# A change to a kernel

A Trainium2 kernel in raw Bass. Each change is traced through the code before it is run; then its result is given, and at the end why.

## The inputs

From the reference program:

~~~python
kernel_name = 'mk_gnn_resnorm_d2_gnn_r32_424d79'
~~~

The reference program's inputs, by name, type and shape:

~~~text
x: float32 [3125, 128]
src: int32 [100000]
dst: int32 [100000]
edge_type_9: int32 [100000]
L0_gnn_W_msg: float32 [128, 128]
L0_gnn_b_msg: float32 [128]
L0_gnn_edge_embed: float32 [9, 128]
L0_gnn_W_ih: float32 [384, 128]
L0_gnn_W_hh: float32 [384, 128]
L0_gnn_b_ih: float32 [384]
L0_gnn_b_hh: float32 [384]
L1_gnn_w_self1: float32 [128, 256]
L1_gnn_w_neigh1: float32 [128, 256]
L1_gnn_b1: float32 [256]
L1_gnn_w_self2: float32 [256, 128]
L1_gnn_w_neigh2: float32 [256, 128]
L1_gnn_b2: float32 [128]
~~~

## The kernel

This version passes the check below. Parts that the changes do not touch are left out, as marked.

~~~python
import concourse.bass as bass
from concourse import mybir
from contextlib import ExitStack
N, E, F, H2, NTYPE = 3125, 100000, 128, 256, 9
P = 128
TILES = -(-N // P)
LAST = N - (TILES - 1) * P
LASTW = 64
DW = (TILES - 1) * P + LASTW
CHUNKS = -(-E // P)
FULL = E // P
TAIL = E - FULL * P
U = 6
V = U // 2
SHARES = ((0, 1, 2), (3, 4, 5), (6, 7))
LEAST = len(SHARES)
assert CHUNKS < 1 << 10 and -(-CHUNKS // U) < 1 << 8 and TILES * -(-CHUNKS // U) < 1 << 12
LAG = 3
DIVIDE = -(-(1 << 16) // U)
assert all(n * DIVIDE >> 16 == n // U for n in range(CHUNKS + U)) and (CHUNKS + U) * DIVIDE < 1 << 24
CP = CHUNKS + LEAST * U
DIGITS, GROUPS, BITS = 8, 3, 3
MAIN = GROUPS * P
assert DIGITS * BITS <= 24 and DIGITS * GROUPS == TILES - 1
SPAN = MAIN + (LAST + -LAST % 4)
TURNED = MAIN + P
PLANES = TURNED + (DIGITS - 1) * MAIN
PAD_DST = 4000
CENTER = N // 2
NC = TILES // 4
PARTS = 3
CUTS = {"early": (0, 14, 22, TILES), "p1": (0, 7, 12, TILES), "p2": (0, 9, 18, TILES)}
SCRATCH = 2048
def graph_kernel(nc, x, xT, dst_c, dst_t, src_c, src_t, typ_c, typ_t, wmsgT, bmsg, embed, wihT, whhT,
                 bgate, wself1, wneigh1, b1, wself2, wneigh2, b2, x1_dram, y_dram, res_dram, out):
    fp32, bf16, fp16 = mybir.dt.float32, mybir.dt.bfloat16, mybir.dt.float16
    i32, u32 = mybir.dt.int32, mybir.dt.uint32
    ALU, ACT, AX = mybir.AluOpType, mybir.ActivationFunctionType, mybir.AxisListType
    SIZE = {fp32: 4, i32: 4, u32: 4, bf16: 2, fp16: 2}
    ds = bass.ds
    ctx = ExitStack()
    top = [nc.sbuf_base + (-nc.sbuf_base) % 32]
    def nbytes(shape, dt):
        n = SIZE[dt]
        for s in shape[1:]:
            n *= s
        return n + (-n) % 32
    def place(region, name, shape, dt):
        t = nc.alloc_sbuf_tensor_at(name, shape, dt, offset=region[0])
        region[0] += nbytes(shape, dt)
        return t
    def region(size):
        at = top[0]
        top[0] += size + (-size) % 32
        return at
    def sb(name, shape, dt):
        return place(top, name, shape, dt)
    part_bytes = TILES * PARTS * F * 2
    AT_at = region(TILES * DW * 2)
    AT = place([AT_at], "AT", [P, TILES, DW], bf16)
    A_at, B_at, W_at = region(part_bytes), region(part_bytes), region(CP * NTYPE * 2 + TURNED * 4 + 64)
    r = [A_at]
    digits = place(r, "digits", [P, PLANES], i32)
    packedT = place(r, "packedT", [P, TURNED], i32)
    D = place(r, "D", [P, U, P], bf16)
    D_one = place(r, "D_one", [P, U, P], bf16)
    bmsg_b, emb_s = (place(r, n, [NTYPE, F], fp32) for n in ("bmsg_b", "emb_s"))
    assert r[0] <= A_at + part_bytes
    r = [A_at]
    raw_dst, raw_src, raw_typ = (place(r, n, [P, CP], i32) for n in ("raw_dst", "raw_src", "raw_typ"))
    first_i = place(r, "first_i", [TILES, CHUNKS], i32)
    last_i = place(r, "last_i", [TILES, CHUNKS], i32)
    r = [AT_at]
    src_high = place(r, "src_high", [P, CP], i32)
    src_low = place(r, "src_low", [P, CP], i32)
    src_digit = place(r, "src_digit", [P, CP], i32)
    src_w = place(r, "src_w", [P, CP], fp32)
    src_wi = place(r, "src_wi", [P, CP], fp32)
    passed = place(r, "passed", [TILES, CHUNKS], bf16)
    r = [B_at]
    dst2 = place(r, "dst2", [P, CP, 2], fp16)
    w2 = place(r, "w2", [P, CP, 2], bf16)
    col4 = place(r, "col4", [P, CP, 4], fp16)
    S = place(r, "S", [P, U, SPAN], bf16)
    assert r[0] <= B_at + part_bytes
    r = [W_at]
    T = place(r, "T", [P, CP, NTYPE], bf16)
    packed = place(r, "packed", [P, TURNED], fp32)
    x1p = place([A_at], "x1p", [P, TILES, PARTS, F], bf16)
    xp = place([B_at], "xp", [P, TILES, PARTS, F], bf16)
    xstage = place([W_at], "xstage", [P, TILES, F], fp32)
    slot = [place([W_at + 2048 * k], f"slot{k}", [P, 512], fp32) for k in range(8)]
    assert W_at + 8 * 2048 <= top[0]
    iota_h = sb("iota_h", [P, SPAN], fp16)
    tile_off = sb("tile_off", [P, TILES + 1], fp32)
    iota_t = sb("iota_t", [P, 2, P], fp16)
    zero = sb("zero", [P, P], bf16)
    Cn = sb("Cn", [P, 4 * (NC + 1), NTYPE], fp32)
    c_stage = sb("c_stage", [P, 4, NTYPE], fp32)
    count = sb("count", [P, TILES, DIGITS], fp32)
    ident = sb("ident", [P, P], fp32)
    ones = sb("ones", [P, P], fp32)
    before = sb("before", [TILES, TILES], fp32)
    thr = sb("thr", [TILES, 2], fp32)
    tcol = sb("tcol", [TILES, 8], fp32)
    tcol_i = sb("tcol_i", [TILES, 2], i32)
    table = sb("table", [1, 3 * 32], i32)
    shifted = sb("shifted", [1, 2 * 32], i32)
    entries = sb("entries", [1, 32], i32)
    verdict = sb("verdict", [P, 1], fp32)
    flag = sb("flag", [1, 4], fp32)
    flag_i = sb("flag_i", [1, 4], i32)
    ideg = sb("ideg", [P, TILES], fp32)
    wmsg_s = sb("wmsg_s", [F, F], fp32)
    wih_s = sb("wih_s", [F, 3, F], fp32)
    whh_s = sb("whh_s", [F, 3, F], fp32)
    ws1 = sb("ws1", [F, 2, F], fp32)
    wn1 = sb("wn1", [F, 2, F], fp32)
    ws2 = sb("ws2", [F, 2, F], fp32)
# ... lines 120 to 133 left out
    g_onehot = place(r, "g_onehot", [P, TILES * P], fp32)
    g_src = place(r, "g_src", [P, CP], i32)
    g_dst_i = place(r, "g_dst_i", [P, CP], i32)
    g_typ_i = place(r, "g_typ_i", [P, CP], i32)
    g_dst = place(r, "g_dst", [P, CP], fp32)
    g_typ = place(r, "g_typ", [P, CP], fp32)
    g_idx = place(r, "g_idx", [P, 1], i32)
    g_rows = place(r, "g_rows", [P, F], fp32)
# ... lines 142 to 144 left out
    with ctx:
        PS = ctx.enter_context(nc.psum_tensor("PS", [P, 8, 512], fp32))
        sems = {}
        def sem(name):
            if name not in sems:
                sems[name] = ctx.enter_context(nc.semaphore(name))
            return sems[name]
# ... lines 152 to 159 left out
        def tile_entry(eng, t):
            entry = eng.value_load(entries[0:1, ds(t, 1)], min_val=0, max_val=(1 << 30) - 1)
            lo = (entry & 1023).with_bounds(min_val=0, max_val=CHUNKS - 1)
            nb = ((entry >> 10) & 255).with_bounds(min_val=LEAST, max_val=-(-CHUNKS // U))
            st = (entry >> 18).with_bounds(min_val=0, max_val=TILES * -(-CHUNKS // U))
            return lo, nb, st
        def settle(eng, name):
            eng.sem_inc(sem(name), 1)
        def by_twos(q, start, end):
            return q.with_bounds(min_val=start, max_val=end - 2 + (end - start) % 2)
        def first_chunk(lo, i):
            return (lo + i * U).with_bounds(min_val=0, max_val=CP - U)
        def is_general(eng):
            return eng.value_load(flag_i[0:1, 0:1], min_val=0, max_val=1)
        def general_rows(dve, v, general):
            def call(n):
                with dve.If(general):
                    if n == 0:
                        dve.wait_ge(sem("g_edges_in"), 96)
                        v.tensor_copy(g_dst[:, :], g_dst_i[:, :])
                        v.tensor_scalar(g_typ[:, :], g_typ_i[:, :], 0.0, float(NTYPE - 1), ALU.max, ALU.min).then_inc(sem("g_start"), 1)
                    else:
                        dve.wait_ge(sem("g_copied"), n)
                        v.memset(flag[:, 2:3], 0.0).then_inc(sem("g_start"), 1)
                    dve.wait_ge(sem("g_start"), n + 1)
                    with dve.Fori(0, CHUNKS) as c:
                        dve.wait_ge(sem("g_used"), c + n * CHUNKS)
                        v.tensor_scalar(g_onehot[:, :], g_iota[:, :], g_dst[:, ds(c, 1)], None, ALU.is_equal).then_inc(sem("g_onehot_set"), 1)
                        if n == 0:
                            v.tensor_scalar(g_rows[:, 0:NTYPE], g_iota[:, 0:NTYPE], g_typ[:, ds(c, 1)], None, ALU.is_equal).then_inc(sem("g_types_set"), 1)
                        else:
                            v.tensor_copy(g_idx[:, :], g_src[:, ds(c, 1)]).then_inc(sem("g_idx_set"), 1)
                with dve.Else():
                    dve.nop()
            return call
        def plane(f):
            return (TURNED + (f - 1) * MAIN, MAIN) if f else (0, TURNED)
        block = ctx.enter_context(nc.Block())
        def is_general_after_flag(eng):
            eng.wait_ge(sem("flag_set"), 1)
            return is_general(eng)
        @block.sync
        def _(sp):
            sp.wait_ge(sem("pads_set"), 1)
            for name, ti, m, t in (("dst_in", raw_dst, dst_c, dst_t), ("src_in", raw_src, src_c, src_t),
                                   ("typ_in", raw_typ, typ_c, typ_t)):
                sp.dma_start(ti[:, 0:FULL], m).then_inc(sem(name), 16)
# ... lines 207 to 225 left out
            def pass1(q, w, cols, rows):
                if not isinstance(q, int) or q > 0:
                    sp.wait_ge(sem("p1_y"), q)
                sp.dma_start(slot[2][:, 0:cols], xT[:, ds(q * 512, cols)]).then_inc(sem("p1_xT_in"), 16)
                sp.wait_ge(sem("p1_x1"), q + 1)
                if rows == P:
                    sp.dma_start(x1_dram[ds(q * 512, 512), :].rearrange("(t p) f -> p t f", p=P),
                                 slot[5][:, :].rearrange("p (t f) -> p t f", f=F)).then_inc(sem("p1_x1_out"), 16)
                else:
                    sp.dma_start(x1_dram[ds(q * 512, LASTW), :], slot[5][0:LASTW, 0:F]).then_inc(sem("p1_x1_out"), 16)
            sp.wait_ge(sem("x_split"), NC + 1)
            with sp.Fori(0, NC) as q:
# ... lines 238 to 240 left out
            def rows_dma(dram, sl, q, last, store, name):
                if last:
                    at, tile_rows = dram[ds(q * 512, LASTW), :], sl[0:LASTW, 0:F]
                else:
                    at = dram[ds(q * 512, 512), :].rearrange("(t p) f -> p t f", p=P)
                    tile_rows = sl[:, :].rearrange("p (t f) -> p t f", f=F)
                to, of = (at, tile_rows) if store else (tile_rows, at)
                sp.dma_start(to, of).then_inc(sem(name), 16)
            def pass2_store(q, last):
                sp.wait_ge(sem("p2_yf"), q + 1)
                rows_dma(y_dram, slot[4], q, last, True, "p2_y_out")
                sp.wait_ge(sem("p2_res"), q + 1)
                rows_dma(res_dram, slot[5], q, last, True, "p2_res_out")
# ... lines 254 to 265 left out
            def rows_in(q, par, last=False):
                if not isinstance(q, int) or q >= 2:
                    sp.wait_ge(sem("p3_sum"), 3 * (q - 1))
                rows_dma(res_dram, slot[par], q, last, False, f"p3_in{par}")
                rows_dma(x1_dram, slot[2 + par], q, last, False, f"p3_in{par}")
            def rows_out(q, par):
                sp.wait_ge(sem("p3_out"), q + 1)
                rows_dma(out, slot[6 + par], q, False, True, f"p3_stored{par}")
            sp.wait_ge(sem("p2_done"), 1)
            rows_in(0, 0)
            rows_in(1, 1)
            with sp.Fori(0, NC - 2, 2) as q:
                q = by_twos(q, 0, NC - 2)
                rows_in(q + 2, 0)
                rows_out(q, 0)
                rows_in(q + 3, 1)
                rows_out(q + 1, 1)
            rows_in(NC, 0, last=True)
            rows_out(NC - 2, 0)
            rows_out(NC - 1, 1)
            sp.wait_ge(sem("p3_out"), NC + 1)
            sp.dma_start(out[NC * 512:N, :], slot[6][0:LAST, 0:F]).then_inc(sem("p3_stored0"), 16)
            sp.wait_ge(sem("p3_stored0"), 16 * (NC // 2 + 1))
            sp.wait_ge(sem("p3_stored1"), 16 * (NC // 2))
        @block.gpsimd
        def _(pool):
            g = nc.gpsimd
            g.memset(raw_dst[:, FULL:CP], PAD_DST)
            g.memset(raw_src[:, FULL:CP], 0)
            g.memset(raw_typ[:, FULL:CP], 0).then_inc(sem("pads_set"), 1)
            g.iota(iota_h[:, :], pattern=[[1, SPAN]], base=0, channel_multiplier=0, allow_small_or_imprecise_dtypes=True)
            g.iota(tile_off[:, :], pattern=[[P, TILES + 1]], base=-CENTER, channel_multiplier=0, allow_small_or_imprecise_dtypes=True)
            g.iota(thr[:, :], pattern=[[P, 2]], base=0, channel_multiplier=P, allow_small_or_imprecise_dtypes=True)
            g.memset(zero[:, :], 0.0)
            g.memset(ones[:, :], 1.0)
            g.memset(eps[:, :], 1e-5)
            g.memset(Cn[:, TILES:, :], 0.0)
            g.memset(before[:, :], 1.0)
            g.memset(ident[:, :], 0.0).then_inc(sem("filled"), 1)
            pool.wait_ge(sem("filled"), 1)
            g.affine_select(out=before[:, :], in_=before[:, :], compare_op=ALU.is_gt, fill=0.0,
                            base=0, pattern=[[1, TILES]], channel_multiplier=-1)
            g.affine_select(out=ident[:, :], in_=ident[:, :], compare_op=ALU.not_equal, fill=1.0,
                            base=0, pattern=[[-1, P]], channel_multiplier=1).then_inc(sem("consts"), 1)
            def tile_iota(t, par):
                g.tensor_tensor(iota_t[:, par, :], iota_h[:, 0:P], tile_off[:, ds(t, 1)].to_broadcast([P, P]), ALU.add).then_inc(sem("iota_t_set"), 1)
            g.memset(packed[:, SPAN:], 0.0)
            tile_iota(0, 0)
            tile_iota(1, 1)
            pool.wait_ge(sem("entries_set"), 1)
            with pool.Fori(1, TILES, 2) as t:
                t = by_twos(t, 1, TILES)
                for n in range(2):
                    if n == 0:
                        _, _, st = tile_entry(pool, t)
                        pool.wait_ge(sem("D_one_set"), st * 2)
                        tile_iota(t + 1, 0)
                    else:
                        _, _, st = tile_entry(pool, t + 1)
                        pool.wait_ge(sem("D_one_set"), st * 2)
                        tile_iota(t + 2, 1)
            pool.wait_ge(sem("tiles_summed"), TILES)
            g.memset(xp[:, TILES - 1, :, :], 0.0).then_inc(sem("xp_zeroed"), 1)
            pool.wait_ge(sem("digits_stored"), (TILES + 1) * DIGITS)
            g.memset(x1p[:, TILES - 1, :, :], 0.0).then_inc(sem("x1p_zeroed"), 1)
            general = is_general_after_flag(pool)
            with pool.If(general):
                pool.wait_ge(sem("early_sums"), 1)
                g.memset(g_dst_i[:, FULL:CP], PAD_DST)
                g.memset(g_src[:, FULL:CP], 0)
                g.memset(g_typ_i[:, FULL:CP], 0)
                g.memset(g_sum[:, TILES:, :], 0.0)
                g.iota(g_iota[:, :], pattern=[[1, TILES * P]], base=0, channel_multiplier=0,
                       allow_small_or_imprecise_dtypes=True).then_inc(sem("g_pads_set"), 1)
            with pool.Else():
                pool.nop()
            def gather(call, table_dram):
                with pool.If(general):
                    with pool.Fori(0, CHUNKS) as c:
                        pool.wait_ge(sem("g_idx_set"), c + (call - 1) * CHUNKS + 1)
                        settle(pool, "pool_settled")
                        g.indirect_dma_start(g_rows[:, :], None, table_dram,
                                             bass.IndirectOffsetOnAxis(ap=g_idx[:, 0:1].bitcast(u32), axis=0)).then_inc(sem("g_rows_in"), 16)
                with pool.Else():
                    pool.nop()
            def low_parts(name, target, q, last):
                rows, k = (LASTW, 1) if last else (P, 4)
                full = slot[5 if name == "p1" else 4][0:rows, 0:k * F].rearrange("p (t f) -> p t f", f=F)
                rest = slot[6 if name == "p1" else 7][0:rows, 0:k * F].rearrange("p (t f) -> p t f", f=F)
                hi, mid, low = (target[0:rows, ds(4 * q, k), n, :] for n in range(PARTS))
                pool.wait_ge(sem(f"{name}_hi"), q + 1)
                g.tensor_tensor(rest, full, hi, ALU.subtract).then_inc(sem(f"{name}_rest"), 1)
                pool.wait_ge(sem(f"{name}_mid"), q + 1)
                g.tensor_tensor(low, rest, mid, ALU.subtract).then_inc(sem(f"{name}_low"), 1)
# ... lines 360 to 377 left out
        def _(dve):
            v = nc.vector
            chain = [0]
            def then(ins):
                chain[0] += 1
                ins.then_inc(sem("dve_chain"), 1)
                dve.wait_ge(sem("dve_chain"), chain[0])
            dve.wait_ge(sem("ends_in"), 48)
            dve.wait_ge(sem("consts"), 1)
            then(v.tensor_scalar(passed[:, :], first_i[:, :], thr[:, 1:2], None, ALU.is_lt, ALU.add, accum_out=tcol[:, 0:1]))
            then(v.tensor_scalar(passed[:, 0:FULL], last_i[:, 0:FULL], thr[:, 0:1], None, ALU.is_lt, ALU.add, accum_out=tcol[:, 1:2]))
            then(v.tensor_scalar(tcol[:, 2:3], tcol[:, 1:2], float(CHUNKS - 1), None, ALU.min))
            then(v.tensor_tensor(tcol[:, 3:4], tcol[:, 0:1], tcol[:, 2:3], ALU.subtract))
            then(v.tensor_scalar(tcol[:, 4:5], tcol[:, 3:4], float((LEAST - 1) * U + 1), float(U - 1), ALU.max, ALU.add))
            then(v.tensor_scalar(tcol[:, 6:7], tcol[:, 4:5], float(DIVIDE), None, ALU.mult))
            then(v.tensor_copy(tcol_i[:, 0:1], tcol[:, 6:7]))
            then(v.tensor_scalar(tcol_i[:, 1:2], tcol_i[:, 0:1], 16, None, ALU.logical_shift_right))
            v.tensor_copy(tcol[:, 5:6], tcol_i[:, 1:2]).then_inc(sem("tile_columns"), 1)
            dve.wait_ge(sem("table_rows"), 1)
            then(v.tensor_copy(table[:, :].rearrange("a (n t) -> a n t", n=3)[:, :, 0:TILES],
                               PS[0:1, 6, 0:96].rearrange("a (n t) -> a n t", n=3)[:, :, 0:TILES]))
            v.tensor_scalar(shifted[:, 0:TILES], table[:, 32:32 + TILES], 10, None, ALU.logical_shift_left)
            then(v.tensor_scalar(shifted[:, 32:32 + TILES], table[:, 64:64 + TILES], 18, None, ALU.logical_shift_left))
            then(v.tensor_tensor(shifted[:, 0:TILES], shifted[:, 0:TILES], shifted[:, 32:32 + TILES], ALU.bitwise_or))
            v.tensor_tensor(entries[:, 0:TILES], table[:, 0:TILES], shifted[:, 0:TILES], ALU.bitwise_or)
            dve.wait_ge(sem("dst_in"), 32)
            v.tensor_scalar(dst2[:, :, :], raw_dst[:, :].unsqueeze(2).to_broadcast([P, CP, 2]), float(-CENTER), None, ALU.add).then_inc(sem("entries_set"), 1)
            dve.wait_ge(sem("src_in"), 32)
            v.tensor_scalar(src_high[:, :], raw_src[:, :], 10, 7, ALU.logical_shift_right, ALU.logical_shift_left)
            v.tensor_scalar(src_low[:, :], raw_src[:, :], P - 1, None, ALU.bitwise_and)
            then(v.tensor_scalar(src_digit[:, :], raw_src[:, :], 7, DIGITS - 1, ALU.logical_shift_right, ALU.bitwise_and))
            v.tensor_tensor(col4[:, :, :], src_high[:, :].unsqueeze(2).to_broadcast([P, CP, 4]), src_low[:, :].unsqueeze(2).to_broadcast([P, CP, 4]), ALU.add)
            v.tensor_scalar(src_w[:, :].bitcast(i32), src_digit[:, :], float(BITS << 23), float(127 << 23), ALU.mult, ALU.add)
            then(v.tensor_scalar(src_wi[:, :].bitcast(i32), src_digit[:, :], float(-(BITS << 23)), float(127 << 23), ALU.mult, ALU.add))
            v.tensor_copy(w2[:, :, :], src_w[:, :].unsqueeze(2).to_broadcast([P, CP, 2]))
            dve.wait_ge(sem("weights_in"), 16 * len(weights))
            v.tensor_tensor(rz_b[:, :], gate_b[:, 0:2], gate_b[:, 3:5], ALU.add)
            v.tensor_tensor(emb_b[:, :], emb_s[:, :], bmsg_b[:, :], ALU.add)
            dve.wait_ge(sem("typ_in"), 32)
            for k in range(NTYPE):
                compare = ALU.is_le if k == 0 else ALU.is_ge if k == NTYPE - 1 else ALU.is_equal
                ins = v.scalar_tensor_tensor(out=T[:, :, k], in0=raw_typ[:, :], scalar=float(k), in1=src_wi[:, :], op0=compare, op1=ALU.mult)
            ins.then_inc(sem("edges_set"), 1)
            dve.wait_ge(sem("edges_set"), 1)
            def take_digits(t, some):
                dve.wait_ge(sem("packedT_in"), t + 1)
                for f in some:
                    dve.wait_ge(sem("digits_stored"), t * DIGITS + (f + 1))
                    at, n = plane(f)
                    v.tensor_scalar(digits[:, at:at + n], packedT[:, 0:n], BITS * f, (1 << BITS) - 1, ALU.logical_shift_right,
                                    ALU.bitwise_and).then_inc(sem("digits_taken"), 1)
            def one_hots(c0, k, par, between_halves=lambda: None):
                for h in range(2):
                    if h == 1:
                        between_halves()
                    half, chunks = slice(h * V, h * V + V), ds(c0 + h * V, V)
                    dve.wait_ge(sem("items_done"), k * U + V * (h + 1))
                    v.tensor_tensor(D_one[:, half, :].rearrange("p u (a b) -> p u a b", b=2),
                                    iota_t[:, par, :].rearrange("p (a b) -> p a b", b=2).unsqueeze(1).to_broadcast([P, V, P // 2, 2]),
                                    dst2[:, chunks, :].unsqueeze(2).to_broadcast([P, V, P // 2, 2]), ALU.is_equal).then_inc(sem("D_one_set"), 1)
                    v.tensor_tensor(S[:, half, :].rearrange("p u (a b) -> p u a b", b=4),
                                    iota_h[:, 0:SPAN].rearrange("p (a b) -> p a b", b=4).unsqueeze(1).to_broadcast([P, V, SPAN // 4, 4]),
                                    col4[:, chunks, :].unsqueeze(2).to_broadcast([P, V, SPAN // 4, 4]), ALU.is_equal).then_inc(sem("S_set"), 1)
                    dve.wait_ge(sem("D_one_set"), k * 2 + (h + 1))
                    v.tensor_tensor(D[:, half, :].rearrange("p u (a b) -> p u a b", b=2),
                                    D_one[:, half, :].rearrange("p u (a b) -> p u a b", b=2),
                                    w2[:, chunks, :].unsqueeze(2).to_broadcast([P, V, P // 2, 2]), ALU.mult).then_inc(sem("D_set"), 1)
            def edge_rows(t, par, between):
                lo, nb, st = tile_entry(dve, t)
                dve.wait_ge(sem("iota_t_set"), t + 1)
                for i in range(LEAST - 1):
                    one_hots(first_chunk(lo, i), st + i, par, lambda: between(i))
                between(LEAST - 1)
                with dve.Fori(LEAST - 1, nb) as i:
                    one_hots(first_chunk(lo, i), st + i, par)
            for t in range(LAG):
                edge_rows(t, t % 2, lambda i: None)
            with dve.Fori(LAG, TILES, 2) as t:
                t = by_twos(t, LAG, TILES)
                for n in range(2):
                    edge_rows(t + n, (LAG + n) % 2, lambda i: take_digits(t + n - LAG, SHARES[i]))
            def x_rest(c):
                dve.wait_ge(sem("x_hi"), c + 1)
                rows, k = (P, 4) if c < NC else (LAST, 1)
                staged = xstage[0:rows, 4 * c:4 * c + k, :]
                v.tensor_tensor(staged, staged, xp[0:rows, 4 * c:4 * c + k, 0, :], ALU.subtract).then_inc(sem("x_rest"), 1)
            x_rest(0)
            for c in range(NC + 1):
                rows, k = (P, 4) if c < NC else (LAST, 1)
                if c < NC:
# ... lines 468 to 478 left out
            dve.wait_ge(sem("digits_stored"), (TILES + 1) * DIGITS)
            v.tensor_reduce(verdict[:, :], count[:, :, :], AX.XY, ALU.add).then_inc(sem("verdict_set"), 1)
            dve.wait_ge(sem("verdict_sum"), 1)
            then(v.tensor_scalar(flag[:, 0:1], PS[0:1, 7, 0:1], float(E), None, ALU.not_equal))
            v.tensor_copy(flag_i[:, 0:1], flag[:, 0:1]).then_inc(sem("flag_set"), 1)
            general = is_general_after_flag(dve)
# ... lines 485 to 487 left out
            dve.wait_ge(sem("types_ready"), 1)
            then(v.tensor_reduce(ideg[:, :], Cn[:, 0:TILES, :], AX.X, ALU.add))
            then(v.tensor_scalar(ideg[:, :], ideg[:, :], 1.0, None, ALU.max))
            then(v.reciprocal(ideg[:, :], ideg[:, :]))
            def inverse_degrees(q, w):
                if not isinstance(q, int) or q > 0:
                    dve.wait_ge(sem("p2_deg_sum"), q)
                    dve.wait_ge(sem("p2_low"), q - 1)
                for n in range(-(-w // P)):
                    ins = v.tensor_copy(slot[7][:, n * P:(n + 1) * P], ideg[:, ds(4 * q + n, 1)].to_broadcast([P, P]))
                ins.then_inc(sem("p2_deg_rows"), 1)
            def pass1(q, w, last):
# ... lines 500 to 506 left out
                dve.wait_ge(sem("p1_low"), q)
                v.scalar_tensor_tensor(out=tt, in0=PS[:, 7, 0:w], scalar=gate_b[:, 5:6], in1=rr, op0=ALU.add, op1=ALU.mult).then_inc(sem("p1_t"), 1)
                dve.wait_ge(sem("p1_t"), 2 * q + 1)
                v.tensor_tensor(tt, tt, PS[:, 6, 0:w], ALU.add).then_inc(sem("p1_t"), 1)
                dve.wait_ge(sem("p1_n"), q + 1)
                v.tensor_tensor(rr, x_, nn, ALU.subtract).then_inc(sem("p1_e"), 1)
                v.tensor_tensor(tt, x_, nn, ALU.add).then_inc(sem("p1_e"), 1)
                dve.wait_ge(sem("p1_e"), 3 * q + 1)
                v.tensor_tensor(zz, zz, rr, ALU.mult).then_inc(sem("p1_e"), 1)
                dve.wait_ge(sem("p1_e"), 3 * q + 3)
                v.tensor_tensor(zz, zz, tt, ALU.add).then_inc(sem("p1_y"), 1)
                dve.wait_ge(sem("p1_yT"), q + 1)
                norm("p1", q, rows, k, lambda n: PS[0:rows, 3, n * F:(n + 1) * F], slot[5], "p1_x1")
            def norm(name, q, rows, k, row_of, to, done, par=None):
                for n in range(k):
                    ins = v.bn_stats(stats[0:rows, n, :], row_of(n))
# ... lines 523 to 532 left out
                for n in range(k):
                    ins = v.tensor_scalar(to[0:rows, n * F:(n + 1) * F], row_of(n), meanvar[0:rows, n, 0:1],
                                          rstd[0:rows, n:n + 1], ALU.subtract, ALU.mult)
                ins.then_inc(sem(done), 1)
            with dve.Fori(0, NC) as q:
# ... lines 538 to 546 left out
            def mean_neighbours(q, w):
                nT = slot[0][:, 0:w]
                dve.wait_ge(sem("p2_deg_sum"), q + 1)
                v.tensor_copy(nT, PS[:, 5, 0:w]).then_inc(sem("p2_deg"), 1)
                dve.wait_ge(sem("p2_deg"), q + 1)
                dve.wait_ge(sem("p2_agg"), q + 1)
                v.tensor_tensor(nT, nT, PS[:, 1 if isinstance(q, int) and q == 0 else 0, 0:w], ALU.mult).then_inc(sem("p2_n"), 1)
            def residual(q, last):
                rows, k = (LASTW, 1) if last else (P, 4)
                dve.wait_ge(sem("p2_y_sum"), q + 1)
                dve.wait_ge(sem("p2_res_out"), 16 * q)
                v.tensor_tensor(slot[5][0:rows, 0:k * F].rearrange("p (t f) -> p t f", f=F),
                                PS[0:rows, 4, 0:k * F].rearrange("p (t f) -> p t f", f=F),
                                b2_b[0:rows, :].unsqueeze(1).to_broadcast([rows, k, F]), ALU.add).then_inc(sem("p2_res"), 1)
            mean_neighbours(0, 512)
            with dve.Fori(1, NC) as q:
# ... lines 563 to 575 left out
            def pass3(q, par, last):
# ... lines 577 to 580 left out
                v.tensor_reduce(total.rearrange("p (t f) -> p t f", f=F),
                                PS[0:rows, 4 * par:4 * par + k, 0:PARTS * F].rearrange("p t (s f) -> p t f s", s=PARTS),
                                AX.X, ALU.add).then_inc(sem("p3_sum"), 1)
                dve.wait_ge(sem("p3_sum"), 3 * q + 1)
                dve.wait_ge(sem(f"p3_in{par}"), (q - par) * 16 + 32)
                for n in range(k):
                    cols = slice(n * F, (n + 1) * F)
                    ins = v.scalar_tensor_tensor(out=total[:, cols], in0=total[:, cols], scalar=ideg[0:rows, ds(4 * q + n, 1)],
                                                 in1=slot[par][0:rows, cols], op0=ALU.mult, op1=ALU.add)
                ins.then_inc(sem("p3_sum"), 1)
                dve.wait_ge(sem("p3_sum"), 3 * q + 2)
                v.tensor_tensor(total, total, slot[2 + par][0:rows, 0:k * F], ALU.add).then_inc(sem("p3_sum"), 1)
                dve.wait_ge(sem("p3_sum"), 3 * q + 3)
                dve.wait_ge(sem(f"p3_stored{par}"), (q - par) * 8)
# ... lines 595 to 600 left out
        @block.tensor
        def _(pe):
            mm = nc.tensor.matmul
            pe.wait_ge(sem("consts"), 1)
            pe.wait_ge(sem("tile_columns"), 1)
            mm(PS[0:1, 6, 0:TILES], tcol[:, 2:3], ident[0:TILES, 0:TILES], start=True, stop=True)
            mm(PS[0:1, 6, 32:32 + TILES], tcol[:, 5:6], ident[0:TILES, 0:TILES], start=True, stop=True)
            mm(PS[0:1, 6, 64:64 + TILES], tcol[:, 5:6], before[:, :], start=True, stop=True).then_inc(sem("table_rows"), 1)
            mm(PS[:, 7, 0:16], zero[:, :], zero[:, 0:16], start=True, stop=True).then_inc(sem("items_done"), U)
            zeros = zero[:, 0:1].to_broadcast([P, 512])
            zeros_b = zero[:, 0:1].to_broadcast([P, SPAN + NTYPE])
            def count_tile(t, par):
                lo, nb, st = tile_entry(pe, t)
                if not isinstance(t, int) or t >= 2:
                    pe.wait_ge(sem("packed_out"), t - 1)
                mm(PS[:, par, 0:SPAN + NTYPE], zero[:, :], zeros_b, start=True, stop=False)
                with pe.Fori(0, nb) as i:
                    k = st + i
                    c0 = first_chunk(lo, i)
                    for u in range(U):
                        if u % V == 0:
                            pe.wait_ge(sem("S_set"), k * 2 + (u // V + 1))
                            pe.wait_ge(sem("D_set"), k * 2 + (u // V + 1))
                        rows = D[:, u, :]
                        mm(PS[:, par, 0:SPAN], rows, S[:, u, :], start=False, stop=False)
                        mm(PS[:, par, SPAN:SPAN + NTYPE], rows, T[:, ds(c0 + u, 1), :], start=False, stop=False).then_inc(sem("items_done"), 1)
                mm(PS[:, par, 0:SPAN + NTYPE], zero[:, :], zeros_b, start=False, stop=True).then_inc(sem("tiles_summed"), 1)
            def turn_tile(t):
                pe.wait_ge(sem("packed_out"), t + 1)
                if not isinstance(t, int) or t > 0:
                    pe.wait_ge(sem("packedT_in"), t)
                for g in range(GROUPS + 1):
                    ins = nc.tensor.transpose(PS[:, 4, g * P:(g + 1) * P], packed[:, g * P:(g + 1) * P], ident[:, :])
                ins.then_inc(sem("turned"), 1)
            pe.wait_ge(sem("entries_set"), 1)
            count_tile(0, 0)
            with pe.Fori(1, TILES, 2) as t:
                t = by_twos(t, 1, TILES)
                count_tile(t, 1)
                turn_tile(t - 1)
                count_tile(t + 1, 0)
                turn_tile(t)
            def early_share(share):
                for j in range(CUTS["early"][share], CUTS["early"][share + 1]):
                    if j % 4 == 0:
                        pe.wait_ge(sem("x_split"), j // 4 + 1)
                    for s in range(PARTS):
                        ins = mm(PS[:, 0, :], xp[:, j, s, :], AT[:, j, 0:512],
                                 start=(j == 0 and s == 0), stop=(j == TILES - 1 and s == PARTS - 1))
                return ins
# ... lines 651 to 684 left out
            def agg_staged(name, q, w, bank=0):
                pe.wait_ge(sem(f"{name}_sum_staged"), q + 1)
                for n in range(-(-w // P)):
                    rows = min(P, w - n * P)
                    ins = nc.tensor.transpose(PS[:, bank, n * P:n * P + rows], g_stage[0:rows, n, :], ident[0:rows, 0:rows])
                ins.then_inc(sem(f"{name}_agg"), 1)
            def agg_share(name, parts, q, w, share):
# ... lines 692 to 696 left out
                with pe.Else():
                    for j in range(CUTS[name][share], CUTS[name][share + 1]):
                        for s in range(PARTS):
                            ins = mm(PS[:, 0, 0:w], parts[:, j, s, :], AT[:, j, ds(q * 512, w)],
                                     start=(j == 0 and s == 0), stop=(j == TILES - 1 and s == PARTS - 1))
                    if share == 2:
                        ins.then_inc(sem(f"{name}_agg"), 1)
                pe.nop()
            def turn_types(name, q, w):
                pe.wait_ge(sem(f"{name}_types_staged"), q + 1)
                for n in range(-(-w // P)):
                    rows = min(P, w - n * P)
                    ins = nc.tensor.transpose(PS[0:NTYPE, 2, n * P:n * P + rows], c_stage[0:rows, n, :], ident[0:rows, 0:rows])
                ins.then_inc(sem(f"{name}_typeT"), 1)
            def messages(q, w):
                pe.wait_ge(sem("p1_s"), q + 1)
                pe.wait_ge(sem("p1_c"), q + 1)
                pe.wait_ge(sem("p1_x1"), q)
                mm(PS[:, 3, 0:w], wmsg_s[:, :], slot[0][:, 0:w], start=True, stop=False)
                mm(PS[:, 3, 0:w], emb_b[:, :], slot[7][0:NTYPE, 0:w], start=False, stop=True).then_inc(sem("p1_m_sum"), 1)
            def gates(q, w):
                pe.wait_ge(sem("p1_m"), q + 1)
                pe.wait_ge(sem("p1_xT_in"), 16 * (q + 1))
                m, x_ = slot[1][:, 0:w], slot[2][:, 0:w]
                for g in range(2):
                    mm(PS[:, 4 + g, 0:w], wih_s[:, g, :], m, start=True, stop=False)
                    mm(PS[:, 4 + g, 0:w], whh_s[:, g, :], x_, start=False, stop=True)
                mm(PS[:, 7, 0:w], whh_s[:, 2, :], x_, start=True, stop=True)
                mm(PS[:, 6, 0:w], wih_s[:, 2, :], m, start=True, stop=True).then_inc(sem("p1_gates"), 1)
            def rows_back(q, w):
                pe.wait_ge(sem("p1_y"), q + 1)
                for n in range(-(-w // P)):
                    rows = min(P, w - n * P)
                    ins = nc.tensor.transpose(PS[0:rows, 3, n * P:(n + 1) * P], slot[4][:, n * P:n * P + rows], ident[:, :])
                ins.then_inc(sem("p1_yT"), 1)
            def agg(name, parts, q, w, between):
                if name == "p1":
                    pe.wait_ge(sem("p1_s"), q)
                elif not isinstance(q, int) or q > 1:
                    pe.wait_ge(sem("p2_n"), q)
                for share in range(3):
                    agg_share(name, parts, q, w, share)
                    between[share]()
# ... lines 740 to 747 left out
            def p1_step(q, w, wprev):
                agg("p1", xp, q, w, [lambda: messages(q - 1, wprev), lambda: gates(q - 1, wprev),
                                     lambda: rows_back(q - 1, wprev)])
                pe.wait_ge(sem("p1_c"), q)
                turn_types("p1", q, w)
            with pe.Fori(1, NC) as q:
                p1_step(q, 512, 512)
            def p2_first(j0, j1):
                pe.wait_ge(sem("p1_low"), -(-j1 // 4))
                with pe.If(general):
                    pe.nop()
                with pe.Else():
                    for j in range(j0, j1):
                        for s in range(PARTS):
                            mm(PS[:, 1, :], x1p[:, j, s, :], AT[:, j, 0:512], start=(j == 0 and s == 0), stop=False)
                pe.nop()
            def messages_first():
                p2_first(0, 5)
                messages(NC - 1, 512)
                p2_first(5, 6)
            def gates_first():
                gates(NC - 1, 512)
                p2_first(6, 13)
            agg("p1", xp, NC, LASTW, [messages_first, gates_first, lambda: None])
            pe.wait_ge(sem("p1_c"), NC)
            turn_types("p1", NC, LASTW)
# ... lines 774 to 793 left out
            def degrees(q, w):
                pe.wait_ge(sem("p2_deg_rows"), q + 1)
                if not isinstance(q, int) or q > 0:
                    pe.wait_ge(sem("p2_deg"), q)
                for n in range(-(-w // P)):
                    rows = min(P, w - n * P)
                    ins = nc.tensor.transpose(PS[:, 5, n * P:n * P + rows], slot[7][0:rows, n * P:(n + 1) * P], ident[0:rows, 0:rows])
                ins.then_inc(sem("p2_deg_sum"), 1)
            def hidden(q, w):
                pe.wait_ge(sem("p2_n"), q + 1)
                pe.wait_ge(sem("p2_x1c"), q + 1)
                pe.wait_ge(sem("p2_h"), 2 * q)
                for a in range(2):
                    mm(PS[:, 6 + a, 0:w], ws1[:, a, :], slot[3][:, 0:w], start=True, stop=False)
                    mm(PS[:, 6 + a, 0:w], wn1[:, a, :], slot[0][:, 0:w], start=False, stop=True).then_inc(sem("p2_h_sum"), 1)
# ... lines 809 to 830 left out
            def p2_step(q, w):
                def inputs():
                    hidden(q - 1, 512)
                    chunk_inputs(q, w)
                agg("p2", x1p, q, w, [inputs, lambda: degrees(q, w), lambda: second(q - 1, 512)])
# ... lines 836 to 859 left out
            def rows_staged(n, rows, q, par, done):
                mm(PS[0:rows, 4 * par + n, 0:F], ident[:, 0:rows], g_sum[:, ds(4 * q + n, 1), :].rearrange("p a f -> p (a f)"), start=True, stop=True)
                ins = mm(PS[0:rows, 4 * par + n, F:PARTS * F], zero[:, 0:rows], zero[:, 0:1].to_broadcast([P, (PARTS - 1) * F]), start=True, stop=True)
                if done:
                    ins.then_inc(sem("p3_agg"), 1)
            def agg_rows(q, par, last):
# ... lines 866 to 871 left out
                with pe.Else():
                    for n, rows in tiles:
                        for j in range(TILES):
                            ins = mm(PS[0:rows, 4 * par + n, 0:PARTS * F], AT[:, j, ds(q * 512 + n * P, rows)],
                                     xp[:, j, :, :].rearrange("p s f -> p (s f)"), start=(j == 0), stop=(j == TILES - 1))
                    ins.then_inc(sem("p3_agg"), 1)
# ... lines 878 to 895 left out
        def _(act):
            a = nc.scalar
            def packed_out(t, par):
                act.wait_ge(sem("tiles_summed"), t + 1)
                act.wait_ge(sem("turned"), t)
                a.activation(packed[:, 0:SPAN], PS[:, par, 0:SPAN], ACT.Copy)
                a.activation(Cn[:, ds(t, 1), :].rearrange("p a k -> p (a k)"), PS[:, par, SPAN:SPAN + NTYPE], ACT.Copy).then_inc(sem("packed_out"), 1)
            def packedT_in(t):
                act.wait_ge(sem("turned"), t + 1)
                act.wait_ge(sem("digits_taken"), t * DIGITS)
                a.activation(packedT[:, :], PS[:, 4, :], ACT.Copy).then_inc(sem("packedT_in"), 1)
            def store_digits(t, w, some=range(DIGITS)):
                for f in some:
                    act.wait_ge(sem("digits_taken"), t * DIGITS + f + 1)
                    at, n = plane(f)
                    a.activation(AT[:, f:f + n // P * DIGITS - DIGITS + 1:DIGITS, ds(t * P, w)],
                                 digits[:, at:at + n].rearrange("p (g m) -> p g m", m=P)[:, :, 0:w], ACT.Copy,
                                 accum_out=count[:, ds(t, 1), f:f + 1].rearrange("p a b -> p (a b)")).then_inc(sem("digits_stored"), 1)
            act.sem_inc(sem("digits_stored"), DIGITS)
            def tile_steps(t, par):
                if not isinstance(t, int) or t >= LAG:
                    for share in SHARES:
                        store_digits(t - LAG, P, share)
                if not isinstance(t, int) or t >= 1:
                    packed_out(t - 1, par)
                if not isinstance(t, int) or t >= 2:
                    packedT_in(t - 2)
            for t in range(LAG):
                tile_steps(t, (t - 1) % 2)
            with act.Fori(LAG, TILES, 2) as t:
                t = by_twos(t, LAG, TILES)
                for n in range(2):
                    tile_steps(t + n, n)
            packed_out(TILES - 1, (TILES - 1) % 2)
            for c in range(NC + 1):
                rows, k = (P, 4) if c < NC else (LAST, 1)
                act.wait_ge(sem(f"x_in{c}"), 16)
                if c == NC:
                    act.wait_ge(sem("xp_zeroed"), 1)
                a.activation(xp[0:rows, 4 * c:4 * c + k, 0, :], xstage[0:rows, 4 * c:4 * c + k, :], ACT.Copy).then_inc(sem("x_hi"), 1)
            store_digits(TILES - 3, P)
            packedT_in(TILES - 2)
            store_digits(TILES - 2, P)
            packedT_in(TILES - 1)
            store_digits(TILES - 1, LASTW)
            general = is_general_after_flag(act)
            def general_out(n):
                with act.If(general):
                    act.wait_ge(sem("g_summed"), n + 1)
                    if n == 0:
                        ins = a.activation(Cn[:, 0:TILES, :].rearrange("p t k -> p (t k)"), PS[:, 0, 0:TILES * NTYPE], ACT.Copy)
                    else:
                        for b in range(-(-TILES // 4)):
                            k = min(4, TILES - 4 * b)
                            ins = a.activation(g_sum[:, 4 * b:4 * b + k, :], PS[:, b, 0:k * F].rearrange("p (t f) -> p t f", f=F), ACT.Copy)
                    ins.then_inc(sem("g_copied"), 1)
                    act.wait_ge(sem("g_copied"), n + 1)
                with act.Else():
# ... lines 954 to 958 left out
            def sqrt_var(name, q, rows, k):
                act.wait_ge(sem(f"{name}_norm"), 3 * q + 2)
                a.activation(sd[0:rows, 0:k], meanvar[0:rows, 0:k, 1:2].rearrange("p t a -> p (t a)"), ACT.Sqrt, bias=eps[0:rows, :]).then_inc(sem(f"{name}_sd"), 1)
            def high_parts(name, target, full, rest, q, last):
                rows, k = (LASTW, 1) if last else (P, 4)
                if last:
                    act.wait_ge(sem("x1p_zeroed" if name == "p1" else "xp_zeroed"), 1)
                a.activation(target[0:rows, ds(4 * q, k), 0, :], full[0:rows, 0:k * F].rearrange("p (t f) -> p t f", f=F), ACT.Copy).then_inc(sem(f"{name}_hi"), 1)
                act.wait_ge(sem(f"{name}_rest"), q + 1)
                a.activation(target[0:rows, ds(4 * q, k), 1, :], rest[0:rows, 0:k * F].rearrange("p (t f) -> p t f", f=F), ACT.Copy).then_inc(sem(f"{name}_mid"), 1)
            def stage_types(name, q):
                a.activation(c_stage[:, :, :], Cn[:, ds(4 * q, 4), :], ACT.Copy).then_inc(sem(f"{name}_types_staged"), 1)
            def stage_sums(name, q):
                settle(act, "act_settled")
                with act.If(general):
                    a.activation(g_stage[:, :, :], g_sum[:, ds(4 * q, 4), :], ACT.Copy).then_inc(sem(f"{name}_sum_staged"), 1)
                with act.Else():
                    act.nop()
# ... lines 977 to 994 left out
            def normed(q, last):
                sqrt_var("p1", q, LASTW if last else P, 1 if last else 4)
                act.wait_ge(sem("p1_x1"), q + 1)
                high_parts("p1", x1p, slot[5], slot[6], q, last)
# ... lines 999 to 1013 left out
            def inputs_out(q, w):
                act.wait_ge(sem("p2_x1T"), q + 1)
                act.wait_ge(sem("p2_h_sum"), 2 * q)
                a.activation(slot[3][:, 0:w], PS[:, 2 if isinstance(q, int) and q == 0 else 1, 0:w], ACT.Copy).then_inc(sem("p2_x1c"), 1)
            def relu_rows(q, w):
                act.wait_ge(sem("p2_y_sum"), q)
                for n, sl in enumerate((slot[1], slot[6])):
                    act.wait_ge(sem("p2_h_sum"), 2 * q + n + 1)
                    a.activation(sl[:, 0:w], PS[:, 6 + n, 0:w], ACT.Relu, bias=b1_s[:, n:n + 1]).then_inc(sem("p2_h"), 1)
            def second_out(q, last):
                rows, k = (LASTW, 1) if last else (P, 4)
                act.wait_ge(sem("p2_y_sum"), q + 1)
                act.wait_ge(sem("p2_y_out"), 16 * q)
                act.wait_ge(sem("p2_low"), q)
                a.activation(slot[4][0:rows, 0:k * F], PS[0:rows, 3, 0:k * F], ACT.Copy).then_inc(sem("p2_yf"), 1)
                act.wait_ge(sem("p2_yf"), q + 1)
                high_parts("p2", xp, slot[4], slot[7], q, last)
# ... lines 1031 to 1048 left out
def kernel(**inputs):
# ... lines 1050 to 1066 left out
    args = [nc.dram_tensor(k, v.shape, mybir.dt.from_np(v.dtype), kind="ExternalInput").ap() for k, v in arrays.items()]
    fp32 = mybir.dt.float32
    scratch = [nc.dram_tensor(k, (DW, F), fp32, kind="Internal").ap() for k in ("x1_rows", "y_rows", "res_rows")]
    out = nc.dram_tensor("out_rows", (N, F), fp32, kind="ExternalOutput").ap()
# ... lines 1071 to 1073 left out
~~~

## The check

Each version is built for the chip and then run in the instruction-level simulator with its race detector on. The run must end, and the outputs must be finite and agree with the reference within bounds. A version can fail by a data race, a semaphore race, a deadlock, NaN or inf, wrong values, a read of memory that it has not written, or a refusal by the build. The simulator fills memory that was never written with NaN and refuses most reads of bytes that still belong to an earlier tile.

## Change 1, to the kernel above

~~~diff
--- before.py
+++ after.py
@@ -62,8 +62,8 @@
     r = [A_at]
     digits = place(r, "digits", [P, PLANES], i32)
     packedT = place(r, "packedT", [P, TURNED], i32)
-    D = place(r, "D", [P, U, P], bf16)
-    D_one = place(r, "D_one", [P, U, P], bf16)
+    D = place(r, "D", [P, 2, P, V], bf16)
+    D_one = place(r, "D_one", [P, 2, P, V], bf16)
     bmsg_b, emb_s = (place(r, n, [NTYPE, F], fp32) for n in ("bmsg_b", "emb_s"))
     assert r[0] <= A_at + part_bytes
     r = [A_at]
@@ -78,10 +78,12 @@
     src_wi = place(r, "src_wi", [P, CP], fp32)
     passed = place(r, "passed", [TILES, CHUNKS], bf16)
     r = [B_at]
-    dst2 = place(r, "dst2", [P, CP, 2], fp16)
-    w2 = place(r, "w2", [P, CP, 2], bf16)
-    col4 = place(r, "col4", [P, CP, 4], fp16)
-    S = place(r, "S", [P, U, SPAN], bf16)
+    dst_f = place(r, "dst_f", [P, CP], fp16)
+    w_b = place(r, "w_b", [P, CP], bf16)
+    col = place(r, "col", [P, CP], fp16)
+    S = place(r, "S", [P, 2, SPAN, V], bf16)
+    iota_v = place(r, "iota_v", [P, SPAN, V], fp16)
+    iota_t = place(r, "iota_t", [P, 2, P, V], fp16)
     assert r[0] <= B_at + part_bytes
     r = [W_at]
     T = place(r, "T", [P, CP, NTYPE], bf16)
@@ -91,9 +93,8 @@
     xstage = place([W_at], "xstage", [P, TILES, F], fp32)
     slot = [place([W_at + 2048 * k], f"slot{k}", [P, 512], fp32) for k in range(8)]
     assert W_at + 8 * 2048 <= top[0]
-    iota_h = sb("iota_h", [P, SPAN], fp16)
+    iota_h = sb("iota_h", [P, P], fp16)
     tile_off = sb("tile_off", [P, TILES + 1], fp32)
-    iota_t = sb("iota_t", [P, 2, P], fp16)
     zero = sb("zero", [P, P], bf16)
     Cn = sb("Cn", [P, 4 * (NC + 1), NTYPE], fp32)
     c_stage = sb("c_stage", [P, 4, NTYPE], fp32)
@@ -293,7 +294,8 @@
             g.memset(raw_dst[:, FULL:CP], PAD_DST)
             g.memset(raw_src[:, FULL:CP], 0)
             g.memset(raw_typ[:, FULL:CP], 0).then_inc(sem("pads_set"), 1)
-            g.iota(iota_h[:, :], pattern=[[1, SPAN]], base=0, channel_multiplier=0, allow_small_or_imprecise_dtypes=True)
+            g.iota(iota_v[:, :, :], pattern=[[1, SPAN], [0, V]], base=0, channel_multiplier=0, allow_small_or_imprecise_dtypes=True)
+            g.iota(iota_h[:, :], pattern=[[1, P]], base=0, channel_multiplier=0, allow_small_or_imprecise_dtypes=True)
             g.iota(tile_off[:, :], pattern=[[P, TILES + 1]], base=-CENTER, channel_multiplier=0, allow_small_or_imprecise_dtypes=True)
             g.iota(thr[:, :], pattern=[[P, 2]], base=0, channel_multiplier=P, allow_small_or_imprecise_dtypes=True)
             g.memset(zero[:, :], 0.0)
@@ -308,7 +310,7 @@
             g.affine_select(out=ident[:, :], in_=ident[:, :], compare_op=ALU.not_equal, fill=1.0,
                             base=0, pattern=[[-1, P]], channel_multiplier=1).then_inc(sem("consts"), 1)
             def tile_iota(t, par):
-                g.tensor_tensor(iota_t[:, par, :], iota_h[:, 0:P], tile_off[:, ds(t, 1)].to_broadcast([P, P]), ALU.add).then_inc(sem("iota_t_set"), 1)
+                g.tensor_tensor(iota_t[:, par, :, :], iota_v[:, 0:P, :], tile_off[:, ds(t, 1)].unsqueeze(2).to_broadcast([P, P, V]), ALU.add).then_inc(sem("iota_t_set"), 1)
             g.memset(packed[:, SPAN:], 0.0)
             tile_iota(0, 0)
             tile_iota(1, 1)
@@ -401,15 +403,15 @@
             then(v.tensor_tensor(shifted[:, 0:TILES], shifted[:, 0:TILES], shifted[:, 32:32 + TILES], ALU.bitwise_or))
             v.tensor_tensor(entries[:, 0:TILES], table[:, 0:TILES], shifted[:, 0:TILES], ALU.bitwise_or)
             dve.wait_ge(sem("dst_in"), 32)
-            v.tensor_scalar(dst2[:, :, :], raw_dst[:, :].unsqueeze(2).to_broadcast([P, CP, 2]), float(-CENTER), None, ALU.add).then_inc(sem("entries_set"), 1)
+            v.tensor_scalar(dst_f[:, :], raw_dst[:, :], float(-CENTER), None, ALU.add).then_inc(sem("entries_set"), 1)
             dve.wait_ge(sem("src_in"), 32)
             v.tensor_scalar(src_high[:, :], raw_src[:, :], 10, 7, ALU.logical_shift_right, ALU.logical_shift_left)
             v.tensor_scalar(src_low[:, :], raw_src[:, :], P - 1, None, ALU.bitwise_and)
             then(v.tensor_scalar(src_digit[:, :], raw_src[:, :], 7, DIGITS - 1, ALU.logical_shift_right, ALU.bitwise_and))
-            v.tensor_tensor(col4[:, :, :], src_high[:, :].unsqueeze(2).to_broadcast([P, CP, 4]), src_low[:, :].unsqueeze(2).to_broadcast([P, CP, 4]), ALU.add)
+            v.tensor_tensor(col[:, :], src_high[:, :], src_low[:, :], ALU.add)
             v.tensor_scalar(src_w[:, :].bitcast(i32), src_digit[:, :], float(BITS << 23), float(127 << 23), ALU.mult, ALU.add)
             then(v.tensor_scalar(src_wi[:, :].bitcast(i32), src_digit[:, :], float(-(BITS << 23)), float(127 << 23), ALU.mult, ALU.add))
-            v.tensor_copy(w2[:, :, :], src_w[:, :].unsqueeze(2).to_broadcast([P, CP, 2]))
+            v.tensor_copy(w_b[:, :], src_w[:, :])
             dve.wait_ge(sem("weights_in"), 16 * len(weights))
             v.tensor_tensor(rz_b[:, :], gate_b[:, 0:2], gate_b[:, 3:5], ALU.add)
             v.tensor_tensor(emb_b[:, :], emb_s[:, :], bmsg_b[:, :], ALU.add)
@@ -430,18 +432,15 @@
                 for h in range(2):
                     if h == 1:
                         between_halves()
-                    half, chunks = slice(h * V, h * V + V), ds(c0 + h * V, V)
+                    chunks = ds(c0 + h * V, V)
                     dve.wait_ge(sem("items_done"), k * U + V * (h + 1))
-                    v.tensor_tensor(D_one[:, half, :].rearrange("p u (a b) -> p u a b", b=2),
-                                    iota_t[:, par, :].rearrange("p (a b) -> p a b", b=2).unsqueeze(1).to_broadcast([P, V, P // 2, 2]),
-                                    dst2[:, chunks, :].unsqueeze(2).to_broadcast([P, V, P // 2, 2]), ALU.is_equal).then_inc(sem("D_one_set"), 1)
-                    v.tensor_tensor(S[:, half, :].rearrange("p u (a b) -> p u a b", b=4),
-                                    iota_h[:, 0:SPAN].rearrange("p (a b) -> p a b", b=4).unsqueeze(1).to_broadcast([P, V, SPAN // 4, 4]),
-                                    col4[:, chunks, :].unsqueeze(2).to_broadcast([P, V, SPAN // 4, 4]), ALU.is_equal).then_inc(sem("S_set"), 1)
+                    v.tensor_tensor(D_one[:, h, :, :], iota_t[:, par, :, :],
+                                    dst_f[:, chunks].unsqueeze(1).to_broadcast([P, P, V]), ALU.is_equal).then_inc(sem("D_one_set"), 1)
+                    v.tensor_tensor(S[:, h, :, :], iota_v[:, :, :],
+                                    col[:, chunks].unsqueeze(1).to_broadcast([P, SPAN, V]), ALU.is_equal).then_inc(sem("S_set"), 1)
                     dve.wait_ge(sem("D_one_set"), k * 2 + (h + 1))
-                    v.tensor_tensor(D[:, half, :].rearrange("p u (a b) -> p u a b", b=2),
-                                    D_one[:, half, :].rearrange("p u (a b) -> p u a b", b=2),
-                                    w2[:, chunks, :].unsqueeze(2).to_broadcast([P, V, P // 2, 2]), ALU.mult).then_inc(sem("D_set"), 1)
+                    v.tensor_tensor(D[:, h, :, :], D_one[:, h, :, :],
+                                    w_b[:, chunks].unsqueeze(1).to_broadcast([P, P, V]), ALU.mult).then_inc(sem("D_set"), 1)
             def edge_rows(t, par, between):
                 lo, nb, st = tile_entry(dve, t)
                 dve.wait_ge(sem("iota_t_set"), t + 1)
@@ -621,8 +620,8 @@
                         if u % V == 0:
                             pe.wait_ge(sem("S_set"), k * 2 + (u // V + 1))
                             pe.wait_ge(sem("D_set"), k * 2 + (u // V + 1))
-                        rows = D[:, u, :]
-                        mm(PS[:, par, 0:SPAN], rows, S[:, u, :], start=False, stop=False)
+                        rows = D[:, u // V, :, u % V]
+                        mm(PS[:, par, 0:SPAN], rows, S[:, u // V, :, u % V], start=False, stop=False)
                         mm(PS[:, par, SPAN:SPAN + NTYPE], rows, T[:, ds(c0 + u, 1), :], start=False, stop=False).then_inc(sem("items_done"), 1)
                 mm(PS[:, par, 0:SPAN + NTYPE], zero[:, :], zeros_b, start=False, stop=True).then_inc(sem("tiles_summed"), 1)
             def turn_tile(t):
@@ -927,6 +926,7 @@
                 for n in range(2):
                     tile_steps(t + n, n)
             packed_out(TILES - 1, (TILES - 1) % 2)
+            act.wait_ge(sem("iota_t_set"), TILES + 1)
             for c in range(NC + 1):
                 rows, k = (P, 4) if c < NC else (LAST, 1)
                 act.wait_ge(sem(f"x_in{c}"), 16)
~~~

### Trace

1. Hunks in order.
 - `D`, `D_one`: `[P, U, P]` becomes `[P, 2, P, V]` in region A.
 - Region B: `dst2`, `w2`, `col4` become `dst_f`, `w_b`, `col`; `S` becomes `[P, 2, SPAN, V]`; `iota_v` and `iota_t` are placed there.
 - `iota_h` shrinks to `[P, P]`; the old `iota_t` leaves the persistent area.
 - Pool: an iota for `iota_v` with pattern `[[1, SPAN], [0, V]]`, then a shorter `iota_h`.
 - `tile_iota`: 3-D output, reading `iota_v` and `tile_off`.
 - DVE: plain writes of `dst_f`, `col`, `w_b`; `one_hots` in the chunk-innermost layout.
 - PE: strided reads `D[:, u // V, :, u % V]` and `S[:, u // V, :, u % V]`.
 - ACT: `act.wait_ge(sem("iota_t_set"), TILES + 1)` before the x split.

2. Constants. TILES = 25, LAST = 53, CHUNKS = 782, U = 6, V = 3, CP = 800, MAIN = 384, SPAN = 384 + 56 = 440, `part_bytes` = 25·3·128·2 = 19200.

3. Space. `D` is 2·128·3·2 = 1536 bytes, equal to 6·128·2, so region A stays at 12800 + 2048 + 1536 + 1536 + 512 + 512 = 18944, below 19200. Region B is 1600·3 + 5280 + 2640 + 1536 = 14256, below 19200. The persistent area loses 624 bytes for `iota_h` and 1536/3 = 512 for the old `iota_t`. Both asserts hold.

4. First writes. `dst_f[:, :]`, `col[:, :]` and `w_b[:, :]` are written over all 800 columns. The largest chunk read is `first_chunk` at most 794, plus 3 for the half, plus 2, which is 799. In bounds. The three keep their predecessors' positions on DVE, and `entries_set` still sits on the `dst_f` write; the `then` chain and the `edges_set` wait come before `one_hots`.

5. Values. Largest `col`: source 3124 gives (3 << 7) + 52 = 436, below 440 and exact in fp16. `dst_f` runs from -1562 to 1562, exact. A pad is 4000 − 1562 = 2438, even, hence representable and above the largest real tile value. `iota_t` for tile 25 reaches 3200 + 127 − 1562 = 1765, exact.

6. Is `iota_v` ready for DVE? It is the Pool instruction where the `iota_h` iota stood, before the memset that increments `filled`; Pool then does `pool.wait_ge(sem("filled"), 1)` and later increments `consts`. DVE begins with `dve.wait_ge(sem("ends_in"), 48)` and `dve.wait_ge(sem("consts"), 1)`. The Trainium skill describes GpSimd as FIFO per Q7 core and warns only about partitions another core wrote; all these ops stay in their own partitions. So `tile_iota` reading `iota_v` is served by the core that wrote it and is ordered by Pool's wait on `filled`, and the ordering to DVE is carried by `consts`, and additionally by `iota_t_set`, which follows on Pool.

7. Shapes of `tile_iota`. Output `[P, P, V]`; `iota_v[:, 0:P, :]` is `[P, P, V]`; `tile_off[:, ds(t, 1)]` is `[P, 1]`, unsqueezed to `[P, 1, 1]`, broadcast to `[P, P, V]`. Element (d, v) is d + 128t − 1562 for each v. SBUF only, legal for GpSimd. The zero step in the iota pattern repeats each value V times; the Trainium skill does not say anything against it.

8. `one_hots`, k = 0, h = 0. PE's fourth mm gives `items_done` = 6; DVE waits for 0 + 3, passes. `D_one[:, 0, d, v] = (iota_t(d) == dst_f[c0 + v])`. `S[:, 0, m, v] = (m == col[c0 + v])`. After `D_one_set` ≥ 1, `D` is that times `w_b[c0 + v]`. The h = 1 half uses c0 + 3 + v and waits for 6. PE at u = 4 reads half 1, v = 1, chunk c0 + 4, matching `T[:, ds(c0 + u, 1), :]`. Indices agree for every u.

9. Reuse of the halves. At k = 1, h = 0, DVE waits for 9 = 6 + 3 items: u = 0, 1, 2 of step 0 are done, exactly the readers of half 0. At h = 1 it waits for 12, all six. PE waits `S_set` and `D_set` at 2k + 1 and 2k + 2. A middle step, k = 100, gives 603 and 606, the same pattern. Halves are contiguous and disjoint: 768 bytes each in `D`, 2640 in `S`. Strided PE reads stay within one half.

10. Are strided PE operands legal? `D[:, h, :, v]` is 128 columns with step 3 elements, `S[:, h, :, v]` is 440 with step 3. The partition is still dim 0, addresses are bf16 aligned, and the Trainium skill's Fast Weight Load condition allows a column step up to 1024. PSUM output is unchanged: 440 + 9 columns of one bank. The DVE operands are SBUF, starting at partition 0, so no quadrant mismatch.

11. Ping-pong of `iota_t`. At t = 1 Pool waits `D_one_set` ≥ 2·st(1), meaning tile 0's reads of parity 0 are complete, then writes tile 2. The last trip, t = 23, writes tile 24 into parity 0 and tile 25 into parity 1 after 2·st(24), when tile 23 is finished. DVE waits `iota_t_set` ≥ t + 1. Increments total 2 + 24 = 26 = TILES + 1.

12. New hazard: `iota_v` and `iota_t` now lie under `xp`. `iota_t` occupies B bytes 12720 to 14256; an `xp` tile is 768 bytes, so the x split hits it at tiles 16 to 18, and `iota_v` at 13 to 16. Could the unused-by-DVE tile 25 write still be pending? `act.wait_ge(sem("iota_t_set"), TILES + 1)` demands 26, covering Pool's last write and its read of `iota_v`. Closed.

13. DVE's reads of the same bytes: `packed_out(24)` waits `tiles_summed` ≥ 25, and PE got there only after the final `S_set` and `D_set`; `D_set` follows the DVE wait on `D_one_set`. So every DVE reader is finished before ACT writes `xp`. `x_rest` waits for `x_hi`, hence follows. Pool's memset of `xp[:, 24]` covers bytes 18432 to 19200, beyond 14256, and is after its own iotas.

14. Can the new wait hang? Pool's loop depends on `entries_set` and `D_one_set`; DVE's final tiles depend on digits that ACT has already stored before reaching the wait. Nothing Pool's loop needs comes from ACT after that line. Only Pool increments the semaphore and nothing clears it, so no semaphore race.

15. Remaining users of `iota_h`: the printed ones all moved to `iota_v`; lines 120 to 133 and 468 to 478 are left out and are not guessed at. The general path has its own `g_iota`.

16. Forecast: no fault stands. The riskiest new access is ACT's write of `xp` over `iota_v` and `iota_t`, closed by the added `iota_t_set` wait together with `tiles_summed`. A small doubt remains over the zero-step iota pattern at the build.

Verdict before the run: it passes the check (chance of passing: 88 in 100).

### Result

The version passed the check. It also gave the right result on a Trainium2 chip.

## Why change 1 passed

A near version failed with a data race:

~~~text
RaceCondition: Single-core race (core 0)
WRITE(xp_76) without proper synchronization with prior op READ(iota_v_71) which is Pool instruction #47, but this WRITE is only synchronized with Pool instructions through #46.
Prior Instruction I-393 :  PL TensorTensor out=[dt.float16@iota_t_72_set+384:[[768, 128], [1, 384]]] in=[dt.float16@iota_v_71_set:[[1320, 128], [1, 384]], dt.float32@tile_off_87_set:R[Pool_tmp_398][[26, 128], [0, 128], [0, 3]]] op=AluOpType.add  update:S[iota_t_set]++1
[cut]
~~~

From that version to this one:

~~~diff
--- before.py
+++ after.py
@@ -927,4 +927,5 @@
                     tile_steps(t + n, n)
             packed_out(TILES - 1, (TILES - 1) % 2)
+            act.wait_ge(sem("iota_t_set"), TILES + 1)
             for c in range(NC + 1):
                 rows, k = (P, 4) if c < NC else (LAST, 1)
~~~

The risky place is region B. `iota_v` (bytes 10080 to 12720) and `iota_t` (12736 to 14272) now lie under `xp`, whose tiles of 768 bytes meet them at tiles 13 to 18.

Most readers are ordered already. `packed_out(TILES - 1, ...)` waits for 25 `tiles_summed`, and PE reaches that only after DVE's last one-hots. DVE in turn waited `iota_t_set` at `t + 1`, at most 25. Pool, however, computes one tile more: its last trip, t = 23, runs `tile_iota(t + 2, 1)` for tile 25, which no DVE trip waits for. Increments total 2 + 24 = 26.

`act.wait_ge(sem("iota_t_set"), TILES + 1)` demands that 26th increment before the first `xp` write.

The near version differs by that line alone. Its message names a write of `xp_76` against Pool #47, a `TensorTensor` reading `iota_v_71`, synchronized only through #46. The output offset 384 = 128·3 is parity 1, so the instruction is likely tile 25's iota; the tile number itself sits in a register. The rule comes from the code and the message: a wait must cover the surplus producer too. The version also gave the right result on a chip.

The trace in hindsight. Steps 11 and 12 decided it: they counted 26 increments, named the tile 25 iota that DVE never awaits, and closed it with the added wait. The near version's message confirms that pair.

Step 3 is false in two numbers. The first is in "The persistent area loses 624 bytes for `iota_h`". `nbytes` rounds up to 32, so 880 becomes 896, and 896 − 256 = 640. The same rounding gives `iota_v` 2656 bytes, so region B ends at 14272, not 14256, and step 12's `iota_t` runs from 12736 to 14272; it still meets tiles 16 to 18. The asserts are unaffected.

The other numbers recount correctly, among them 18944, 799, 436 and 603/606. Step 10 leans on a Fast Weight Load condition, which concerns speed rather than legality; the pass and the chip run settle that operand. They also settle the doubt in steps 7 and 16 over the zero-step iota pattern. Step 15 rests on left-out lines.

To carry over. When buffers move into a region that a later phase overwrites, count every producer and reader of the old bytes, including a surplus last iteration that no consumer awaits, and check that the overwriter's wait covers its final increment.
